# A change to a kernel

A Trainium2 kernel in raw Bass. Each change is traced through the code before it is run; then its result is given, and at the end why.

## The inputs

From the reference program:

~~~python
kernel_name = 'mk_xattn_ffn_d1_seqx_r4_a95ef8'
~~~

The reference program's inputs, by name, type and shape:

~~~text
x: float32 [8, 256, 512]
ctx_512: float32 [8, 256, 128]
L0_ffn_gate_w: float32 [512, 8]
L0_ffn_w_gate: float32 [8, 512, 352]
L0_ffn_w_up: float32 [8, 512, 352]
L0_ffn_w_down: float32 [8, 352, 512]
L0_ffn_sw_gate: float32 [512, 704]
L0_ffn_sw_up: float32 [512, 704]
L0_ffn_sw_down: float32 [704, 512]
~~~

## The kernel

This version passes the check below. Parts that the changes do not touch are left out, as marked.

~~~python
from contextlib import ExitStack
import concourse.bass as bass
from concourse import mybir
P = 128
F32 = mybir.dt.float32
F32R = mybir.dt.float32r
BF16 = mybir.dt.bfloat16
I32 = mybir.dt.int32
U32 = mybir.dt.uint32
ALU = mybir.AluOpType
ACT = mybir.ActivationFunctionType
AX_X = mybir.AxisListType.X
B, S, E = 8, 256, 512
KV, G, D = 8, 4, 16
H = KV * G
T = B * S
NT = T // P
ST = S // P
EC = E // P
HALF = KV // 2
# ... lines 21 to 24 left out
NE, TOP, HID = 8, 2, 352
SETS = 2
# ... lines 27 to 29 left out
W_COLS = DOWN_AT + HC * E
PIECES = 4
SLOT_TILES = (TOP * T) // P + NE - 1
LOOP_TILES = 4
# ... lines 34 to 40 stand in the diff
Q_RUNS = ((0, 3, 0, 1), (0, 2, 3, 1), (0, 1, 5, 1))
K_RUNS = ((0, 1, 0, 3), (1, 1, 3, 2), (2, 1, 5, 1))
ROWS = TERMS * D
ROWS_MAX = ROWS + 2
def rsqrt_newton(eng, chain, out, variance, v, t):
    chain(eng.tensor_scalar(v, variance, EPS, None, ALU.add))
    chain(eng.tensor_scalar(out.bitcast(I32), v.bitcast(I32), -0.5, RSQRT_SEED, ALU.mult, ALU.add))
    chain(eng.tensor_scalar(v, v, -0.5, None, ALU.mult))
    for _ in range(NEWTON):
        chain(eng.tensor_tensor(t, out, out, ALU.mult))
        chain(eng.tensor_tensor(t, t, v, ALU.mult))
        chain(eng.scalar_tensor_tensor(out=out, in0=t, scalar=1.5, in1=out, op0=ALU.add, op1=ALU.mult))
# ... lines 53 to 74 left out
    for s, job, away in JOBS:
# ... lines 76 to 86 left out
def attention(nc, x_res, ident, ident_bf, ln2, x, ctx512, q_scr, k_scr, xg, sh, sl, shared_src):
    mean2, rstd2 = ln2
    x_dram = x.rearrange("b (t p) e -> b p t e", p=P)
    ctx_dram = ctx512.rearrange("b (t p) e -> b p t e", p=P)
    with ExitStack() as ctx:
        def sb(name, shape, dt=F32):
            return ctx.enter_context(nc.sbuf_tensor(name, shape, dt))
        def psum(name, shape, dt=F32):
            return ctx.enter_context(nc.psum_tensor(name, shape, dt))
        def sem(name):
            return ctx.enter_context(nc.semaphore(name))
        stats = sb("stats", [P, NT, 6])
        mean_var = sb("mean_var", [P, NT, 2])
        rstd = sb("rstd", [P, NT])
        var = sb("var", [P, NT])
        newton = sb("newton", [P, NT])
# ... lines 103 to 134 left out
        ln_step = sem("ln_step")
# ... lines 136 to 162 left out
        block = ctx.enter_context(nc.Block())
# ... lines 164 to 355 left out
        def _(dve):
            done = [0]
            def chain(ins):
                done[0] += 1
                ins.then_inc(ln_step, 1)
                dve.wait_ge(ln_step, done[0])
            def statistics(t0, t1):
# ... lines 363 to 375 stand in the diff
                t = ST * b + st
                nc.vector.tensor_scalar(xn[:, st], x_res[:, bass.ds(t, 1), :].rearrange("p o c -> p (o c)"), mean_var[:, bass.ds(t, 1), 0],
                                        rstd[:, bass.ds(t, 1)], ALU.subtract, ALU.mult).then_inc(xn_ready[st], 1)
            def query_rest(b, n, st):
# ... lines 380 to 382 left out
                nc.vector.tensor_tensor(q_rest[:], job_bank(f"query_{st}", n).rearrange("p (c s) -> p c s", s=P), q_part[:, n % 2, :, 0, st * P:(st + 1) * P],
                                        ALU.subtract).then_inc(job_read[f"query_{st}"], 1)
# ... lines 385 to 437 left out
            for b in range(2):
# ... lines 439 to 444 left out
                for st in range(ST):
# ... lines 446 to 449 left out
                    if b == 0:
# ... lines 451 to 454 left out
                        nc.vector.tensor_tensor(low, q_rest[:], middle, ALU.subtract).then_inc(q_split, 1)
            key_rest(1, 1)
            for k in range(KV):
                for st in range(ST):
                    take_max(0, 0, k, st)
                if k == HALF - 1:
                    split_max(0, 0, 0)
# ... lines 462 to 502 stand in the diff
                if job.startswith("out"):
                    half, st = job_index(job)
# ... lines 505 to 507 left out
            def do_job(name, b, n):
                if not name.startswith(("max", "out")):
                    bank = job_bank(name, n)
                if name.startswith("query"):
                    st = int(name[-1])
                    pe.wait_ge(xn_ready[st], b + 1)
                    for c in range(EC):
                        last = nc.tensor.transpose(bank[:, c * P:(c + 1) * P], xn[:, st, c * P:(c + 1) * P], ident[:])
                elif name == "key":
                    pe.wait_ge(ctx_loaded[n % 2], 8 * (b - n % 2) + 16)
                    for st in range(ST):
                        last = nc.tensor.transpose(bank[:, st * P:(st + 1) * P], ctx_cur[:, n % 2, st], ident[:])
# ... lines 520 to 608 left out
class Splitter:
    def __init__(self, nc, pool, stage, high_loaded, stage_loaded, split):
        self.nc, self.pool, self.stage = nc, pool, stage
        self.high_loaded, self.stage_loaded, self.split = high_loaded, stage_loaded, split
    @staticmethod
    def part(buffer, piece):
        col, rows, chunks, width, _ = piece
        return buffer[0:rows, col:col + chunks * width].rearrange("p (c j) -> p c j", j=width)
    def staged(self, k, piece):
        _, rows, chunks, width, _ = piece
# ... lines 619 to 623 left out
    def subtract(self, k, piece, high, low):
        self.pool.wait_ge(self.high_loaded[k % PIECES], 16 * (k // PIECES) + 16)
        self.pool.wait_ge(self.stage_loaded[k % 2], 16 * (k // 2) + 16)
# ... lines 627 to 633 stand in the diff
            return ctx.enter_context(nc.sbuf_tensor(name, shape, dt))
        def psum(name, shape, dt=F32):
            return ctx.enter_context(nc.psum_tensor(name, shape, dt))
        def sem(name):
            return ctx.enter_context(nc.semaphore(name))
        GT = 4
        xn = sb("xn2", [P, 2, E])
# ... lines 641 to 689 stand in the diff
                act.wait_ge(turned, t + 1)
                nc.scalar.activation(xt[:, (nt // GT) % 2, :, (nt % GT) * P:(nt % GT + 1) * P], ps_t[:, nt % 2].rearrange("p (c s) -> p c s", s=P),
                                     ACT.Copy).then_inc(copied, 1)
            for t in range(NT):
                copy_tile(t, t)
                if t % GT == GT - 1:
                    g = t // GT
# ... lines 697 to 703 stand in the diff
            def project(g):
                pe.wait_ge(copied, GT * g + GT)
                if g >= 1:
                    pe.wait_ge(lt_ready, g)
                for c in range(EC):
                    last = nc.tensor.matmul(ps_l[:], gw[:, c], xt[:, g % 2, c], start=(c == 0), stop=(c == EC - 1))
                last.then_inc(projected, 1)
            def turn_back(g):
                pe.wait_ge(lt_ready, g + 1)
                for j in range(GT):
                    last = nc.tensor.transpose(ps_r[:, GT * g + j], lt[:, g % 2, j * P:(j + 1) * P], ident[0:NE, 0:NE])
                last.then_inc(back, 1)
            for t in range(NT):
                pe.wait_ge(xn_ready, t + 1)
                if t >= 2:
                    pe.wait_ge(copied, t - 1)
                for c in range(EC):
                    last = nc.tensor.transpose(ps_t[:, t % 2, c * P:(c + 1) * P], xn[:, t % 2, c * P:(c + 1) * P], ident[:])
                last.then_inc(turned, 1)
                if t % GT == 1 and t > GT:
                    turn_back(t // GT - 1)
                if t % GT == 0 and t >= GT:
# ... lines 726 to 735 stand in the diff
            def chain(ins):
                done[0] += 1
                ins.then_inc(step, 1)
                dve.wait_ge(step, done[0])
            for t in range(NT):
                if t >= 2:
                    dve.wait_ge(turned, t - 1)
# ... lines 743 to 805 stand in the diff
    units = SETS * t_n
    r_n = SLOT_TILES if routed else 0
    tag = "a" if routed else "b"
    with ExitStack() as ctx:
        def sb(name, shape, dt=F32):
            return ctx.enter_context(nc.sbuf_tensor(name + tag, shape, dt))
        def psum(name, shape, dt=F32):
            return ctx.enter_context(nc.psum_tensor(name + tag, shape, dt))
        def sem(name):
            return ctx.enter_context(nc.semaphore(name + tag))
        x_in = sb("x_in", [P, 2 if routed else 1, E])
# ... lines 817 to 820 left out
        if routed:
            w_high, w_low = sb("w_high", [P, 2, W_COLS], F32R), sb("w_low", [P, 2, W_COLS], F32R)
            stage = sb("stage", [P, 2, UP_AT])
            to_sort = sb("to_sort", [P, 2, E])
            token = sb("token", [P, 1])
            y_out = to_sort
# ... lines 827 to 832 stand in the diff
        x_turned, x_high_ready, x_split = sem("x_turned"), sem("x_high_ready"), sem("x_split")
        up_done, silu_done, hidden_ready = sem("up_done"), sem("silu_done"), sem("hidden_ready")
        h_turned, h_high_ready, h_split = sem("h_turned"), sem("h_high_ready"), sem("h_split")
# ... lines 836 to 841 stand in the diff
        else:
            y_loaded = [sem(f"y_loaded{i}") for i in range(2)]
            part_ready, result_ready, stored = sem("part_ready"), sem("result_ready"), [sem(f"stored{i}") for i in range(2)]
        block = ctx.enter_context(nc.Block())
        @block.sync
        def _(sp):
            if routed:
                for par in range(2):
                    sp.wait_ge(sorted_[par], 16 * TOP * NT // 2)
# ... lines 851 to 869 left out
            else:
                def store(k, par, t):
                    sp.wait_ge(result_ready, k + 1)
                    sp.dma_start(out[bass.ds(t * P, P), :], result[:, par]).then_inc(stored[par], 16)
                with sp.Fori(0, t_n) as m:
                    store(2 * m, 0, m)
                    store(2 * m + 1, 1, m + t_first)
                for par in range(2):
                    sp.wait_ge(stored[par], 16 * t_n)
        @block.gpsimd
        def _(pool):
            nc.gpsimd.memset(hidden[:, HID:], 0.0).then_inc(pad_set, 1)
            if routed:
# ... lines 883 to 906 stand in the diff
                    for k in some:
                        splitter.subtract(k, pieces[k], w_high[:, e % 2], w_low[:, e % 2])
                        if k + 2 < NE * PIECES:
                            splitter.load_stage(k + 2, pieces[k + 2])
            else:
                def gather(k, nk, par, t):
                    if nk >= 2:
                        pool.wait_ge(result_ready, k - 1)
                    for j in range(TOP):
                        pool.indirect_dma_start(out=y_in[:, par, j], out_offset=None, in_=y[:, :],
                                                in_offset=bass.IndirectOffsetOnAxis(ap=slots[:, j, t:t + 1], axis=0)).then_inc(y_loaded[par], 16)
# ... lines 918 to 923 left out
        def _(act):
            def x_part(a):
                act.wait_ge(x_turned, a + 1)
                nc.scalar.activation(x_high[:], ps_x[:], ACT.Copy).then_inc(x_high_ready, 1)
            def silu(q):
                act.wait_ge(up_done, q + 1)
                nc.scalar.activation(gated[:], ps_g[:, 0:HID], ACT.Silu).then_inc(silu_done, 1)
            def h_part(q):
                act.wait_ge(h_turned, q + 1)
                nc.scalar.activation(h_high[:], ps_h[:], ACT.Copy).then_inc(h_high_ready, 1)
            def shared_tile(m, last):
                silu(2 * m)
                h_part(2 * m)
                silu(2 * m + 1)
                if not last:
                    x_part(m + 1)
                h_part(2 * m + 1)
            x_part(0)
            with act.Fori(0, t_n - 1) as m:
                shared_tile(m, False)
            shared_tile(t_n - 1, not routed)
            if routed:
                with act.Fori(0, r_n - 1) as i:
                    silu(units + i)
                    x_part(t_n + i + 1)
                    h_part(units + i)
                silu(units + r_n - 1)
                h_part(units + r_n - 1)
        @block.vector
        def _(dve):
            def normalize(out_ap, t):
# ... lines 955 to 963 stand in the diff
            def hide(q):
                dve.wait_ge(silu_done, q + 1)
                nc.vector.tensor_tensor(hidden[:, 0:HID], ps_u[:, 0:HID], gated[:], ALU.mult).then_inc(hidden_ready, 1)
# ... lines 967 to 977 stand in the diff
                dve.wait_ge(down_done, 2 * m + 2)
                row = x_res[:, bass.ds(m + t_first, 1), :].rearrange("p o c -> p (o c)")
                nc.vector.tensor_tensor(row, row, ps_y[:], ALU.add).then_inc(y_read, 1)
            def combine(k, nk, par, m, t):
                if routed:
                    return
                dve.wait_ge(y_loaded[par], 32 * m + 32)
                if nk >= 2:
                    dve.wait_ge(stored[par], 16 * m)
                row = x_res[:, bass.ds(t, 1), :].rearrange("p o c -> p (o c)")
                nc.vector.scalar_tensor_tensor(out=result[:, par], in0=y_in[:, par, 0], scalar=weights_out[:, bass.ds(t, 1), 0], in1=row,
                                               op0=ALU.mult, op1=ALU.add).then_inc(part_ready, 1)
                dve.wait_ge(part_ready, k + 1)
                nc.vector.scalar_tensor_tensor(out=result[:, par], in0=y_in[:, par, 1], scalar=weights_out[:, bass.ds(t, 1), 1], in1=result[:, par],
                                               op0=ALU.mult, op1=ALU.add).then_inc(result_ready, 1)
# ... lines 993 to 1023 stand in the diff
                    shared_tile(m, 2)
            shared_tile(t_n - 1, t_n - 1)
            if routed:
                def copy_y(i, ni):
                    dve.wait_ge(down_done, units + i + 1)
                    if ni >= 2:
                        dve.wait_ge(y_stored[ni % 2], 8 * (i - ni % 2))
                    else:
                        dve.wait_ge(sorted_[ni], 16 * TOP * NT // 2)
# ... lines 1033 to 1051 left out
            else:
                add_shared(t_n - 1)
                dve.wait_ge(y_read, t_n)
# ... lines 1055 to 1065 stand in the diff
                if nq >= 1:
                    pe.wait_ge(hidden_ready, q)
                for bank, at in ((ps_g, 0), (ps_u, UP_AT)):
                    for c in range(EC):
                        cols = slice(at + c * HID, at + (c + 1) * HID)
                        for k, (x_part, w_part) in enumerate(((x_high, high), (x_high, low), (x_low, high))):
                            last = nc.tensor.matmul(bank[:, 0:HID], x_part[:, c], w_part(P, cols), start=(c == 0 and k == 0),
                                                    stop=(c == EC - 1 and k == 2))
                last.then_inc(up_done, 1)
            def turn_h(q, nq):
# ... lines 1076 to 1078 left out
                for c in range(HC):
                    last = nc.tensor.transpose(ps_h[:, c], hidden[:, c * P:(c + 1) * P], ident[:])
                last.then_inc(h_turned, 1)
            def down(q, high, low, first, final):
                pe.wait_ge(h_split, q + 1)
                for c in range(HC):
                    rows = P if c < HC - 1 else HID_TAIL
                    cols = slice(DOWN_AT + c * E, DOWN_AT + (c + 1) * E)
                    for k, (h_part, w_part) in enumerate(((h_high, high), (h_high, low), (h_low, high))):
                        last = nc.tensor.matmul(ps_y[:], h_part[0:rows, c], w_part(rows, cols), start=(first and c == 0 and k == 0),
                                                stop=(final and c == HC - 1 and k == 2))
                last.then_inc(down_done, 1)
            def shared(s):
# ... lines 1092 to 1107 stand in the diff
                    pe.wait_ge(y_read, m)
                down(2 * m, *shared(0), True, False)
# ... lines 1110 to 1119 stand in the diff
                return
            def planned(i):
                _, (expert, slot) = nc.values_load_multi_w_load_instructions(plan[0:1, bass.ds(i, 1), :].rearrange("p o k -> p (o k)"),
                                                                           engines=[mybir.EngineType.PE], min_val=0, max_val=NE)
# ... lines 1124 to 1136 left out
            def routed_step(i, ni):
                if ni >= 1:
                    last_tile = planned(i - 1)
                turn_routed(i + 1, ni + 1)
                if ni >= 1:
                    routed_down(i - 1, last_tile)
                else:
                    down(units - 1, *shared(1), False, True)
# ... lines 1145 to 1150 stand in the diff
            with pe.Fori(1, 1 + loops, LOOP_TILES) as i:
                for k in range(LOOP_TILES):
# ... lines 1153 to 1159 left out
def build(nc, x, ctx512, gate_w, w_gate, w_up, w_down, sw_gate, sw_up, sw_down, out):
    q_scr = nc.dram_tensor("q_scr", (B, E, TERMS, S), BF16, kind="Internal").ap()
    k_scr = nc.dram_tensor("k_scr", (B, KV * D, TERMS, S), BF16, kind="Internal").ap()
    xg = nc.dram_tensor("x_sorted", (SLOT_ROWS, E), F32, kind="Internal").ap()
    y = nc.dram_tensor("y_sorted", (SLOT_TILES * P, E), F32, kind="Internal").ap()
    with ExitStack() as ctx:
        def sb(name, shape, dt=F32):
            return ctx.enter_context(nc.sbuf_tensor(name, shape, dt))
        x_res = sb("x_res", [P, NT, E])
        ident = sb("ident", [P, P])
        ident_bf = sb("ident_bf", [P, P], BF16)
        mean2, rstd2 = sb("mean2", [P, NT]), sb("rstd2", [P, NT])
        top_w = sb("top_w", [P, NT, TOP])
        slots = sb("slots", [P, TOP, NT], U32)
# ... lines 1174 to 1183 stand in the diff
    import concourse.bacc as _bacc
    from concourse import mybir as _mybir
# ... lines 1186 to 1196 left out
~~~

## The check

Each version is built for the chip and then run in the instruction-level simulator with its race detector on. The run must end, and the outputs must be finite and agree with the reference within bounds. A version can fail by a data race, a semaphore race, a deadlock, NaN or inf, wrong values, a read of memory that it has not written, or a refusal by the build. The simulator fills memory that was never written with NaN and refuses most reads of bytes that still belong to an earlier tile.

## Change 1, to the kernel above

~~~diff
--- before.py
+++ after.py
@@ -34,7 +34,8 @@
 ZERO_TILES = -(-SLOT_TILES // B)
 SLOT_ROWS = ZERO_TILES * B * P
 NA = NT // 2
-UNITS_A = SETS * NA
+SORT_AT = 3
+SORT_TILES = NT // 4
 Q_PART = (0, 1, 2, 0, 1, 0)
 K_PART = (0, 0, 0, 1, 1, 2)
 TERMS = len(Q_PART)
@@ -363,13 +364,17 @@
                 for t in range(t0, t1):
                     nc.vector.bn_stats(stats[:, t], x_res[:, t]).then_inc(ln_step, 1)
                     done[0] += 1
+                deviations(t0, t1)
+            def deviations(t0, t1, mean_out=None, rstd_out=rstd):
                 dve.wait_ge(ln_step, done[0])
                 for t in range(t0, t1):
                     nc.vector.bn_aggr(mean_var[:, t], stats[:, t]).then_inc(ln_step, 1)
                     done[0] += 1
                 dve.wait_ge(ln_step, done[0])
                 some = slice(t0, t1)
-                rsqrt_newton(nc.vector, chain, rstd[:, some], mean_var[:, some, 1], var[:, some], newton[:, some])
+                if mean_out is not None:
+                    chain(nc.vector.tensor_copy(mean_out[:, some], mean_var[:, some, 0]))
+                rsqrt_newton(nc.vector, chain, rstd_out[:, some], mean_var[:, some, 1], var[:, some], newton[:, some])
             def normalize(b, n, st):
                 if n >= 1:
                     dve.wait_ge(job_done[f"query_{st}"], b)
@@ -462,41 +467,34 @@
                 if k == HALF:
                     max_to_rows(0, 0, 0)
             split_max(0, 0, 1)
-            def statistics_2(t0, t1):
-                for t in range(t0, t1):
-                    nc.vector.bn_aggr(mean_var[:, t], stats[:, t]).then_inc(ln_step, 1)
-                    done[0] += 1
-                dve.wait_ge(ln_step, done[0])
-                some = slice(t0, t1)
-                chain(nc.vector.tensor_copy(mean2[:, some], mean_var[:, some, 0]))
-                rsqrt_newton(nc.vector, chain, rstd2[:, some], mean_var[:, some, 1], var[:, some], newton[:, some])
             def bn_stats_2(t):
                 dve.wait_ge(added, 4 * (t // ST) + 2 + t % ST + 1)
                 nc.vector.bn_stats(stats[:, t], x_res[:, t]).then_inc(ln_step, 1)
                 done[0] += 1
             def turn(b, n):
                 for k in range(KV):
-                    if n == 0 and k == 2:
-                        statistics(4 * ST, NT)
                     if n + 2 < B and k < ST:
                         normalize(b + 2, n + 2, k)
                     for tc in range(ST):
                         if n + 1 < B:
                             take_max(b + 1, n + 1, k, tc)
                         job(2 * k + tc, b, n)
+                        if n == 0 and 4 * ST + 2 * k + tc < NT:
+                            nc.vector.bn_stats(stats[:, 4 * ST + 2 * k + tc], x_res[:, 4 * ST + 2 * k + tc]).then_inc(ln_step, 1)
+                            done[0] += 1
                         if n == B - 1 and 2 * k + tc >= 2:
                             bn_stats_2(2 * k + tc - 2)
                     if n + 1 < B and k % HALF == HALF - 1:
                         split_max(b + 1, n + 1, k // HALF)
+                if n == 0:
+                    deviations(4 * ST, NT)
             each_batch(dve, turn)
-            dve.wait_ge(ln_step, done[0])
-            statistics_2(0, NT - ST)
+            deviations(0, NT - ST, mean2, rstd2)
             for st in range(ST):
                 normalize_out(B - 1, B - 1, f"out_b{st}")
             for st in range(ST):
                 bn_stats_2(NT - ST + st)
-            dve.wait_ge(ln_step, done[0])
-            statistics_2(NT - ST, NT)
+            deviations(NT - ST, NT, mean2, rstd2)
         @block.tensor
         def _(pe):
             def bank_free(job, b):
@@ -627,7 +625,7 @@
         self.nc.gpsimd.tensor_tensor(self.part(low, piece), self.staged(k, piece), self.part(high, piece).bitcast(F32),
                                      ALU.subtract).then_inc(self.split, 1)
         self.pool.wait_ge(self.split, k + 1)
-def gating(nc, x_res, ident, gate_w, ln2, weights_out, slots, plan, ends):
+def router(nc, x_res, ident, gate_w, ln2, exps):
     mean, rstd = ln2
     with ExitStack() as ctx:
         def sb(name, shape, dt=F32):
@@ -641,49 +639,17 @@
         xt = sb("xt2", [P, 2, EC, GT * P])
         gw = sb("gw", [P, EC, NE])
         lt = sb("lt", [NE, 2, GT * P])
-        logits = sb("logits", [P, NT, NE])
-        best = sb("best", [P, NT, NE])
-        index = sb("index", [P, NT, NE], U32)
-        index_f = sb("index_f", [P, TOP, NT])
         row_max = sb("row_max", [P, NT])
-        row_sum = sb("row_sum", [P, NT])
-        expert_no = sb("expert_no", [P, NE])
-        chosen = [sb(f"chosen{k}", [P, NT, NE]) for k in range(TOP)]
-        mask = sb("mask", [P, NT, NE], BF16)
-        before = sb("before", [P, P], BF16)
-        ones = sb("ones", [P, P], BF16)
-        scan = [sb(f"scan{i}", [P, NT, NE]) for i in range(2)]
-        place = sb("place", [P, NT, NE])
-        picked = sb("picked", [P, NT, NE])
-        tiles_i = sb("tiles_i", [P, NE], I32)
-        tiles = sb("tiles", [P, NE])
-        end_sum = [sb(f"end_sum{i}", [P, NE]) for i in range(2)]
-        tile_no = sb("tile_no", [1, SLOT_TILES])
-        passed = sb("passed", [1, SLOT_TILES, NE])
-        expert_of = sb("expert_of", [1, SLOT_TILES])
-        expert_i = sb("expert_i", [1, SLOT_TILES], I32)
         ps_t = psum("ps_t", [P, 2, EC * P])
         ps_l = psum("ps_l", [NE, GT * P])
         ps_r = psum("ps_r", [P, NT, NE])
-        ps_c = psum("ps_c", [P, 2, NT * NE])
-        gw_loaded, const_set = sem("gw_loaded"), sem("const_set")
+        gw_loaded = sem("gw_loaded")
         step, xn_ready, turned, copied = sem("g_step"), sem("g_xn"), sem("g_turned"), sem("g_copied")
-        projected, lt_ready, back, probs_exp, mask_ready, counted = (sem("g_" + s) for s in ("proj", "lt", "back", "exp", "mask", "count"))
-        max_sub = sem("g_maxsub")
+        projected, lt_ready, back, max_sub, exps_ready = (sem("g_" + s) for s in ("projected", "logits_t", "back", "max_sub", "exps"))
         block = ctx.enter_context(nc.Block())
         @block.sync
         def _(sp):
             sp.dma_start(gw[:], gate_w.rearrange("(c p) e -> p c e", p=P)).then_inc(gw_loaded, 16)
-        @block.gpsimd
-        def _(pool):
-            nc.gpsimd.memset(ones[:], 1.0).then_inc(const_set, 1)
-            pool.wait_ge(const_set, 1)
-            nc.gpsimd.affine_select(out=before[:], in_=ones[:], compare_op=ALU.is_gt, fill=0.0, base=0,
-                                    pattern=[[1, P]], channel_multiplier=-1).then_inc(const_set, 1)
-            pool.wait_ge(const_set, 2)
-            nc.gpsimd.iota(expert_no[:], pattern=[[1, NE]], base=0, channel_multiplier=0, allow_small_or_imprecise_dtypes=True).then_inc(const_set, 1)
-            pool.wait_ge(const_set, 3)
-            nc.gpsimd.iota(tile_no[:], pattern=[[1, SLOT_TILES]], base=0, channel_multiplier=0, allow_small_or_imprecise_dtypes=True).then_inc(const_set, 1)
         @block.scalar
         def _(act):
             def copy_tile(t, nt):
@@ -697,7 +663,7 @@
                     act.wait_ge(projected, g + 1)
                     nc.scalar.activation(lt[:, g % 2], ps_l[:], ACT.Copy).then_inc(lt_ready, 1)
             act.wait_ge(max_sub, 1)
-            nc.scalar.activation(logits[:], logits[:], ACT.Exp).then_inc(probs_exp, 1)
+            nc.scalar.activation(exps[:], exps[:], ACT.Exp).then_inc(exps_ready, 1)
         @block.tensor
         def _(pe):
             pe.wait_ge(gw_loaded, 16)
@@ -726,10 +692,6 @@
                     project(t // GT - 1)
             project(NT // GT - 1)
             turn_back(NT // GT - 1)
-            pe.wait_ge(mask_ready, 1)
-            pe.wait_ge(const_set, 2)
-            nc.tensor.matmul(ps_c[:, 0], before[:], mask[:].rearrange("p t e -> p (t e)"), start=True, stop=True)
-            nc.tensor.matmul(ps_c[:, 1], ones[:], mask[:].rearrange("p t e -> p (t e)"), start=True, stop=True).then_inc(counted, 1)
         @block.vector
         def _(dve):
             done = [0]
@@ -743,63 +705,136 @@
                 nc.vector.tensor_scalar(xn[:, t % 2], x_res[:, t], mean[:, t:t + 1], rstd[:, t:t + 1], ALU.subtract, ALU.mult).then_inc(xn_ready, 1)
             dve.wait_ge(back, NT // GT)
             chain(nc.vector.tensor_reduce(row_max[:], ps_r[:], AX_X, ALU.max))
-            nc.vector.tensor_tensor(logits[:], ps_r[:], row_max[:].unsqueeze(2).to_broadcast([P, NT, NE]), ALU.subtract).then_inc(max_sub, 1)
-            dve.wait_ge(probs_exp, 1)
-            chain(nc.vector.tensor_reduce(row_sum[:], logits[:], AX_X, ALU.add))
-            chain(nc.vector.reciprocal(row_sum[:], row_sum[:]))
-            chain(nc.vector.tensor_tensor(logits[:], logits[:], row_sum[:].unsqueeze(2).to_broadcast([P, NT, NE]), ALU.mult))
+            nc.vector.tensor_tensor(exps[:], ps_r[:], row_max[:].unsqueeze(2).to_broadcast([P, NT, NE]), ALU.subtract).then_inc(max_sub, 1)
+class Routing:
+    STEPS = 12
+    def __init__(self, nc, region, exps, weights_out, slots, plan, ends, ps_count, sems):
+        self.nc, self.exps, self.weights_out, self.slots, self.plan, self.ends = nc, exps, weights_out, slots, plan, ends
+        self.step, self.const_set, self.mask_ready, self.counted, self.slots_ready, self.plan_ready = sems
+        self.before_tile, self.of_tile = (ps_count[:, k].rearrange("p (t e) -> p t e", e=NE) for k in range(2))
+        self.ps_count = ps_count
+        self.done = 0
+        at = 0
+        def scratch(shape, dt=F32):
+            nonlocal at
+            n = 1
+            for size in shape:
+                n *= size
+            words = n if dt != BF16 else n // 2
+            view = region[:, at:at + words].bitcast(dt)
+            at += words
+            if len(shape) == 1:
+                return view
+            return view.rearrange("p (a b) -> p a b", b=shape[1])
+        self.row_sum = scratch([NT])
+        self.best = scratch([NT, NE])
+        self.index = scratch([NT, NE], U32)
+        self.index_f = scratch([TOP, NT])
+        self.chosen = [scratch([NT, NE]) for _ in range(TOP)]
+        self.mask = scratch([NT, NE], BF16)
+        self.before = scratch([P], BF16)
+        self.ones = scratch([P], BF16)
+        self.scan = [scratch([NT, NE]) for _ in range(2)]
+        self.place = scratch([NT, NE])
+        self.picked = scratch([NT, NE])
+        self.tiles_i = scratch([NE], I32)
+        self.tiles = scratch([NE])
+        self.end_sum = [scratch([NE]) for _ in range(2)]
+        self.expert_no = scratch([NE])
+        self.tile_no = scratch([SLOT_TILES])
+        self.passed = scratch([SLOT_TILES, NE])
+        self.expert_of = scratch([SLOT_TILES])
+        self.expert_i = scratch([SLOT_TILES], I32)
+        self.kept = [scratch([E]) for _ in range(SORT_AT)]
+    def constants(self, pool):
+        nc, set_ = self.nc, self.const_set
+        nc.gpsimd.memset(self.ones, 1.0).then_inc(set_, 1)
+        pool.wait_ge(set_, 1)
+        nc.gpsimd.affine_select(out=self.before, in_=self.ones, compare_op=ALU.is_gt, fill=0.0, base=0,
+                                pattern=[[1, P]], channel_multiplier=-1).then_inc(set_, 1)
+        pool.wait_ge(set_, 2)
+        nc.gpsimd.iota(self.expert_no, pattern=[[1, NE]], base=0, channel_multiplier=0, allow_small_or_imprecise_dtypes=True).then_inc(set_, 1)
+        pool.wait_ge(set_, 3)
+        nc.gpsimd.iota(self.tile_no[0:1], pattern=[[1, SLOT_TILES]], base=0, channel_multiplier=0, allow_small_or_imprecise_dtypes=True).then_inc(set_, 1)
+        pool.wait_ge(set_, 4)
+    def count(self, pe):
+        pe.wait_ge(self.mask_ready, 1)
+        pe.wait_ge(self.const_set, 2)
+        mask = self.mask.rearrange("p t e -> p (t e)")
+        self.nc.tensor.matmul(self.ps_count[:, 0], self.before, mask, start=True, stop=True)
+        self.nc.tensor.matmul(self.ps_count[:, 1], self.ones, mask, start=True, stop=True).then_inc(self.counted, 1)
+    def running_sum(self, dve, buffers, n, doublings):
+        for d in doublings:
+            away, src, dst = 1 << d, buffers[d % 2], buffers[1 - d % 2]
+            self.note(dve, self.nc.vector.tensor_copy(dst[:, 0:away], src[:, 0:away]))
+            self.chain(dve, self.nc.vector.tensor_tensor(dst[:, away:n], src[:, away:n], src[:, 0:n - away], ALU.add))
+    def note(self, dve, ins):
+        self.done += 1
+        ins.then_inc(self.step, 1)
+    def chain(self, dve, ins):
+        self.note(dve, ins)
+        dve.wait_ge(self.step, self.done)
+    def vector_step(self, dve, k):
+        nc = self.nc
+        exps, best, index, index_f, chosen, scan, place, tiles = (self.exps, self.best, self.index, self.index_f, self.chosen,
+                                                                  self.scan, self.place, self.tiles)
+        total, end = scan[(NT.bit_length() - 1) % 2], self.end_sum[(NE.bit_length() - 1) % 2]
+        if k == 0:
+            self.chain(dve, nc.vector.tensor_reduce(self.row_sum, exps[:], AX_X, ALU.add))
+            self.chain(dve, nc.vector.reciprocal(self.row_sum, self.row_sum))
+            self.chain(dve, nc.vector.tensor_tensor(exps[:], exps[:], self.row_sum.unsqueeze(2).to_broadcast([P, NT, NE]), ALU.mult))
+        elif k == 1:
             for t in range(NT):
-                nc.vector.max(best[:, t], logits[:, t]).then_inc(step, 1)
-            done[0] += NT
-            dve.wait_ge(step, done[0])
+                self.note(dve, nc.vector.max(best[:, t], exps[:, t]))
+            dve.wait_ge(self.step, self.done)
+        elif k == 2:
             for t in range(NT):
-                nc.vector.max_index(index[:, t], best[:, t], logits[:, t]).then_inc(step, 1)
-            done[0] += NT
-            dve.wait_ge(step, done[0])
-            nc.vector.tensor_copy(weights_out[:], best[:, :, 0:TOP])
-            chain(nc.vector.tensor_copy(index_f[:], index[:, :, 0:TOP].rearrange("p t k -> p k t")))
-            dve.wait_ge(const_set, 4)
-            for k in range(TOP):
-                chain(nc.vector.tensor_tensor(chosen[k][:], expert_no[:].unsqueeze(1).to_broadcast([P, NT, NE]),
-                                              index_f[:, k].unsqueeze(2).to_broadcast([P, NT, NE]), ALU.is_equal))
-            nc.vector.tensor_tensor(mask[:], chosen[0][:], chosen[1][:], ALU.add).then_inc(mask_ready, 1)
-            dve.wait_ge(counted, 1)
-            chain(nc.vector.tensor_copy(scan[0][:], ps_c[:, 1].rearrange("p (t e) -> p t e", e=NE)))
-            away, src = 1, 0
-            while away < NT:
-                nc.vector.tensor_copy(scan[1 - src][:, 0:away], scan[src][:, 0:away]).then_inc(step, 1)
-                done[0] += 1
-                chain(nc.vector.tensor_tensor(scan[1 - src][:, away:NT], scan[src][:, away:NT], scan[src][:, 0:NT - away], ALU.add))
-                away, src = 2 * away, 1 - src
-            total = scan[src]
-            chain(nc.vector.tensor_tensor(place[:], total[:], ps_c[:, 1].rearrange("p (t e) -> p t e", e=NE), ALU.subtract))
-            chain(nc.vector.tensor_tensor(place[:], place[:], ps_c[:, 0].rearrange("p (t e) -> p t e", e=NE), ALU.add))
-            chain(nc.vector.tensor_scalar(tiles_i[:], total[:, NT - 1], float(P - 1), None, ALU.add))
-            chain(nc.vector.tensor_scalar(tiles_i[:], tiles_i[:], P.bit_length() - 1, None, ALU.logical_shift_right))
-            chain(nc.vector.tensor_copy(tiles[:], tiles_i[:]))
-            chain(nc.vector.tensor_copy(end_sum[0][:], tiles[:]))
-            away, src = 1, 0
-            while away < NE:
-                nc.vector.tensor_copy(end_sum[1 - src][:, 0:away], end_sum[src][:, 0:away]).then_inc(step, 1)
-                done[0] += 1
-                chain(nc.vector.tensor_tensor(end_sum[1 - src][:, away:NE], end_sum[src][:, away:NE], end_sum[src][:, 0:NE - away], ALU.add))
-                away, src = 2 * away, 1 - src
-            end = end_sum[src]
-            chain(nc.vector.tensor_tensor(tiles[:], end[:], tiles[:], ALU.subtract))
-            chain(nc.vector.tensor_scalar(tiles[:], tiles[:], float(P), None, ALU.mult))
-            chain(nc.vector.tensor_tensor(place[:], place[:], tiles[:].unsqueeze(1).to_broadcast([P, NT, NE]), ALU.add))
-            for k in range(TOP):
-                chain(nc.vector.tensor_tensor(picked[:], place[:], chosen[k][:], ALU.mult))
-                chain(nc.vector.tensor_reduce(index_f[:, k], picked[:], AX_X, ALU.add))
-            chain(nc.vector.tensor_copy(slots[:], index_f[:]))
-            chain(nc.vector.tensor_tensor(passed[:], tile_no[:].unsqueeze(2).to_broadcast([1, SLOT_TILES, NE]),
-                                          end[0:1].unsqueeze(1).to_broadcast([1, SLOT_TILES, NE]), ALU.is_ge))
-            chain(nc.vector.tensor_reduce(expert_of[:], passed[:], AX_X, ALU.add))
-            chain(nc.vector.tensor_scalar(expert_i[:], expert_of[:], float(NE - 1), None, ALU.min))
-            chain(nc.vector.tensor_copy(plan[:, 0:SLOT_TILES, 0], expert_i[:]))
-            chain(nc.vector.tensor_scalar(plan[:, 0:SLOT_TILES, 1], expert_i[:], 1, None, ALU.bitwise_and))
-            chain(nc.vector.tensor_copy(ends[:], end[0:1]))
-def feed_forward(nc, tiles, routed, x_res, ident, ln2, shared_w, slots, plan, ends, xg, y, out, weights_out, expert_w):
+                self.note(dve, nc.vector.max_index(index[:, t], best[:, t], exps[:, t]))
+            dve.wait_ge(self.step, self.done)
+        elif k == 3:
+            self.note(dve, nc.vector.tensor_copy(self.weights_out[:], best[:, :, 0:TOP]))
+            self.chain(dve, nc.vector.tensor_copy(index_f, index[:, :, 0:TOP].rearrange("p t k -> p k t")))
+            dve.wait_ge(self.const_set, 4)
+            for c in range(TOP):
+                self.chain(dve, nc.vector.tensor_tensor(chosen[c], self.expert_no.unsqueeze(1).to_broadcast([P, NT, NE]),
+                                                        index_f[:, c].unsqueeze(2).to_broadcast([P, NT, NE]), ALU.is_equal))
+            nc.vector.tensor_tensor(self.mask, chosen[0], chosen[1], ALU.add).then_inc(self.mask_ready, 1)
+        elif k == 4:
+            dve.wait_ge(self.counted, 1)
+            self.chain(dve, nc.vector.tensor_copy(scan[0], self.of_tile))
+            self.running_sum(dve, scan, NT, (0, 1))
+        elif k == 5:
+            self.running_sum(dve, scan, NT, range(2, NT.bit_length() - 1))
+        elif k == 6:
+            self.chain(dve, nc.vector.tensor_tensor(place, total, self.of_tile, ALU.subtract))
+            self.chain(dve, nc.vector.tensor_tensor(place, place, self.before_tile, ALU.add))
+            self.chain(dve, nc.vector.tensor_scalar(self.tiles_i, total[:, NT - 1], float(P - 1), None, ALU.add))
+            self.chain(dve, nc.vector.tensor_scalar(self.tiles_i, self.tiles_i, P.bit_length() - 1, None, ALU.logical_shift_right))
+            self.chain(dve, nc.vector.tensor_copy(tiles, self.tiles_i))
+        elif k == 7:
+            self.chain(dve, nc.vector.tensor_copy(self.end_sum[0], tiles))
+            self.running_sum(dve, self.end_sum, NE, range(NE.bit_length() - 1))
+        elif k == 8:
+            self.chain(dve, nc.vector.tensor_tensor(tiles, end, tiles, ALU.subtract))
+            self.chain(dve, nc.vector.tensor_scalar(tiles, tiles, float(P), None, ALU.mult))
+            self.chain(dve, nc.vector.tensor_tensor(place, place, tiles.unsqueeze(1).to_broadcast([P, NT, NE]), ALU.add))
+        elif k == 9:
+            for c in range(TOP):
+                self.chain(dve, nc.vector.tensor_tensor(self.picked, place, chosen[c], ALU.mult))
+                self.chain(dve, nc.vector.tensor_reduce(index_f[:, c], self.picked, AX_X, ALU.add))
+            nc.vector.tensor_copy(self.slots[:], index_f).then_inc(self.slots_ready, 1)
+        elif k == 10:
+            passed, expert_of, expert_i = (a[0:1] for a in (self.passed, self.expert_of, self.expert_i))
+            self.chain(dve, nc.vector.tensor_tensor(passed, self.tile_no[0:1].unsqueeze(2).to_broadcast([1, SLOT_TILES, NE]),
+                                                    end[0:1].unsqueeze(1).to_broadcast([1, SLOT_TILES, NE]), ALU.is_ge))
+            self.chain(dve, nc.vector.tensor_reduce(expert_of, passed, AX_X, ALU.add))
+            self.chain(dve, nc.vector.tensor_scalar(expert_i, expert_of, float(NE - 1), None, ALU.min))
+        else:
+            plan, expert_i = self.plan, self.expert_i[0:1]
+            nc.vector.tensor_copy(plan[:, 0:SLOT_TILES, 0], expert_i).then_inc(self.plan_ready, 1)
+            nc.vector.tensor_scalar(plan[:, 0:SLOT_TILES, 1], expert_i, 1, None, ALU.bitwise_and).then_inc(self.plan_ready, 1)
+            nc.vector.tensor_copy(self.ends[:], end[0:1]).then_inc(self.plan_ready, 1)
+def feed_forward(nc, tiles, routed, exps, x_res, ident, ln2, shared_w, slots, plan, ends, xg, y, out, weights_out, expert_w):
     mean, rstd = ln2
     sh, sl = shared_w
     t_first, t_n = tiles
@@ -827,6 +862,8 @@
         else:
             y_in = sb("y_in", [P, 2, TOP, E])
             result = sb("result", [P, 2, E])
+        def tokens(nm):
+            return routing.kept[nm] if routed and nm < SORT_AT else x_in[:, 0]
         ps_x, ps_g, ps_u = psum("ps_x", [P, EC, P]), psum("ps_g", [P, 512]), psum("ps_u", [P, 512])
         ps_h, ps_y = psum("ps_h", [P, HC, P]), psum("ps_y", [P, E])
         x_normed, x_loaded = sem("x_normed"), [sem(f"x_loaded{i}") for i in range(2)]
@@ -836,6 +873,10 @@
         down_done, y_read = sem("down_done"), sem("y_read")
         pad_set = sem("pad_set")
         if routed:
+            ps_count = psum("ps_count", [P, 2, NT * NE])
+            slots_ready, plan_ready = sem("slots_ready"), sem("plan_ready")
+            sems = tuple(sem(name) for name in ("routing_step", "const_set", "mask_ready", "counted")) + (slots_ready, plan_ready)
+            routing = Routing(nc, w_low[:, 1].bitcast(F32), exps, weights_out, slots, plan, ends, ps_count, sems)
             sort_ready, sorted_ = sem("sort_ready"), [sem(f"sorted{i}") for i in range(2)]
             high_loaded, stage_loaded, weights_split = [sem(f"high_loaded{i}") for i in range(PIECES)], [sem(f"stage_loaded{i}") for i in range(2)], sem("weights_split")
             y_stored, buffer_free = [sem(f"y_stored{i}") for i in range(2)], sem("buffer_free")
@@ -883,24 +924,36 @@
                 pool.wait_ge(pad_set, 1)
                 nc.gpsimd.memset(token[:], 0.0).then_inc(pad_set, 1)
                 pool.wait_ge(pad_set, 2)
+                routing.constants(pool)
+                pool.wait_ge(slots_ready, 1)
                 def scatter(t, par):
-                    pool.wait_ge(sort_ready, t + 1)
+                    if t < SORT_AT:
+                        pool.wait_ge(x_normed, t + 1)
+                    else:
+                        pool.wait_ge(sort_ready, t - SORT_AT + 1)
+                    tile = routing.kept[t] if t < SORT_AT else to_sort[:, par]
                     for k in range(TOP):
                         pool.indirect_dma_start(out=xg[:, :], out_offset=bass.IndirectOffsetOnAxis(ap=slots[:, k, t:t + 1], axis=0),
-                                                in_=to_sort[:, par], in_offset=None).then_inc(sorted_[par], 16)
+                                                in_=tile, in_offset=None).then_inc(sorted_[par], 16)
                 for t in range(NT):
                     scatter(t, t % 2)
                 g, u, d = expert_w
+                pool.wait_ge(plan_ready, 3)
                 splitter = Splitter(nc, pool, stage, high_loaded, stage_loaded, weights_split)
                 pieces = [piece for e in range(NE) for piece in weight_pieces(g[e], u[e], d[e])]
                 for k in range(2):
                     splitter.load_stage(k, pieces[k])
                 for e in range(NE):
+                    if e == 1:
+                        for par in range(2):
+                            pool.wait_ge(sorted_[par], 16 * TOP * NT // 2)
+                        pool.wait_ge(plan_ready, 3)
                     if e >= 2:
                         end = pool.value_load(ends[0:1, e - 2:e - 1], min_val=0, max_val=SLOT_TILES)
                         pool.wait_ge(down_done, end + units)
+                    if e >= 1:
                         nc.gpsimd.tensor_tensor(token[:], token[:], token[:], ALU.add).then_inc(buffer_free, 1)
-                        pool.wait_ge(buffer_free, e - 1)
+                        pool.wait_ge(buffer_free, e)
                     some = range(PIECES * e, PIECES * e + PIECES)
                     for k in some:
                         splitter.load_high(k, pieces[k], w_high[:, e % 2])
@@ -955,9 +1008,9 @@
                 return nc.vector.tensor_scalar(out_ap, x_res[:, bass.ds(t, 1), :].rearrange("p o c -> p (o c)"), mean[:, bass.ds(t, 1)],
                                                rstd[:, bass.ds(t, 1)], ALU.subtract, ALU.mult)
             def x_norm(m, nm):
-                if nm >= 1:
+                if nm > (SORT_AT if routed else 0):
                     dve.wait_ge(x_turned, m)
-                normalize(x_in[:, 0], m + t_first).then_inc(x_normed, 1)
+                normalize(tokens(nm), m + t_first).then_inc(x_normed, 1)
             def x_part(a):
                 dve.wait_ge(x_high_ready, a + 1)
                 nc.vector.tensor_tensor(x_low[:], ps_x[:], x_high[:].bitcast(F32), ALU.subtract).then_inc(x_split, 1)
@@ -967,11 +1020,16 @@
             def h_part(q):
                 dve.wait_ge(h_high_ready, q + 1)
                 nc.vector.tensor_tensor(h_low[:], ps_h[:], h_high[:].bitcast(F32), ALU.subtract).then_inc(h_split, 1)
-            def to_scatter(m, nm, k):
-                if not routed or nm >= NT // 4:
+            def beside(m, nm, k):
+                if not routed or nm >= SORT_AT + SORT_TILES:
                     return
-                t, nt, par = 4 * m + k, 4 * nm + k, k % 2
-                if nt >= 2:
+                if nm < SORT_AT:
+                    routing.vector_step(dve, 4 * nm + k)
+                    return
+                t, nt, par = 4 * (m - SORT_AT) + k, 4 * (nm - SORT_AT) + k, k % 2
+                if nt < SORT_AT:
+                    return
+                if nt >= SORT_AT + 1:
                     dve.wait_ge(sorted_[par], 16 * (t - par))
                 normalize(to_sort[:, par], t).then_inc(sort_ready, 1)
             def add_shared(m):
@@ -993,31 +1051,33 @@
             def shared_tile(m, nm):
                 last = nm == t_n - 1
                 hide(2 * m)
-                to_scatter(m, nm, 0)
+                beside(m, nm, 0)
                 if not last:
-                    x_norm(m + 1, 1)
+                    x_norm(m + 1, nm + 1)
                 if nm >= 1:
                     add_shared(m - 1)
                 h_part(2 * m)
-                to_scatter(m, nm, 1)
+                beside(m, nm, 1)
                 if nm >= 1 and not routed:
                     dve.wait_ge(y_read, m)
                     combine(2 * m - 1, nm, 1, m - 1, m - 1 + t_first)
                 hide(2 * m + 1)
-                to_scatter(m, nm, 2)
+                beside(m, nm, 2)
                 if routed or not last:
                     x_part(m + 1)
                 h_part(2 * m + 1)
-                to_scatter(m, nm, 3)
+                beside(m, nm, 3)
                 combine(2 * m, 2 * nm, 0, m, m)
             x_norm(0, 0)
             x_part(0)
             shared_tile(0, 0)
             if routed:
-                with dve.Fori(1, NT // 4) as m:
-                    shared_tile(m, 1)
-                with dve.Fori(NT // 4, t_n - 1) as m:
-                    shared_tile(m, NT // 4)
+                for m in range(1, SORT_AT + 1):
+                    shared_tile(m, m)
+                with dve.Fori(SORT_AT + 1, SORT_AT + SORT_TILES) as m:
+                    shared_tile(m, SORT_AT + 1)
+                for m in range(SORT_AT + SORT_TILES, t_n - 1):
+                    shared_tile(m, m)
             else:
                 shared_tile(1, 1)
                 with dve.Fori(2, t_n - 1) as m:
@@ -1055,11 +1115,11 @@
                 combine(2 * t_n - 1, 2, 1, t_n - 1, t_n - 1 + t_first)
         @block.tensor
         def _(pe):
-            def turn_x(a, na, buffer=0):
+            def turn_x(a, na, source):
                 if na >= 1:
                     pe.wait_ge(x_split, a)
                 for c in range(EC):
-                    last = nc.tensor.transpose(ps_x[:, c], x_in[:, buffer, c * P:(c + 1) * P], ident[:])
+                    last = nc.tensor.transpose(ps_x[:, c], source[:, c * P:(c + 1) * P], ident[:])
                 last.then_inc(x_turned, 1)
             def up(q, nq, a, high, low):
                 pe.wait_ge(x_split, a + 1)
@@ -1092,16 +1152,18 @@
                 return (lambda rows, cols: sh[0:rows, s, cols]), (lambda rows, cols: sl[0:rows, s, cols])
             def turn_routed(i, ni):
                 pe.wait_ge(x_loaded[ni % 2], 8 * (i - ni % 2) + 16)
-                turn_x(t_n + i, 1, 1 - ni % 2)
+                turn_x(t_n + i, 1, x_in[:, 1 - ni % 2])
             def shared_tile(m, nm, last):
                 up(2 * m, nm, m, *shared(0))
+                if routed and nm == 1:
+                    routing.count(pe)
                 if nm >= 1:
                     down(2 * m - 1, *shared(1), False, True)
                 turn_h(2 * m, nm)
                 up(2 * m + 1, 1, m, *shared(1))
                 if not last:
                     pe.wait_ge(x_normed, m + 2)
-                    turn_x(m + 1, 1)
+                    turn_x(m + 1, 1, tokens(nm + 1))
                 elif routed:
                     turn_routed(0, 0)
                 if nm >= 1:
@@ -1110,10 +1172,11 @@
                 turn_h(2 * m + 1, 1)
             pe.wait_ge(pad_set, 1)
             pe.wait_ge(x_normed, 1)
-            turn_x(0, 0)
+            turn_x(0, 0, tokens(0))
             shared_tile(0, 0, False)
-            with pe.Fori(1, t_n - 1) as m:
-                shared_tile(m, 1, False)
+            shared_tile(1, 1, False)
+            with pe.Fori(2, t_n - 1) as m:
+                shared_tile(m, 2, False)
             shared_tile(t_n - 1, 1, True)
             if not routed:
                 down(units - 1, *shared(1), False, True)
@@ -1145,6 +1208,7 @@
                 next_tile = planned(i + 1)
                 turn_h(units + i, 1)
                 routed_up(i + 1, next_tile)
+            pe.wait_ge(plan_ready, 3)
             routed_up(0, planned(0))
             routed_step(0, 0)
             loops = (r_n - 2) // LOOP_TILES * LOOP_TILES
@@ -1174,10 +1238,11 @@
         plan, ends = sb("plan", [1, SLOT_TILES + LOOP_TILES, 2], I32), sb("ends", [1, NE], I32)
         sh, sl = sb("shared_high", [P, SETS, W_COLS], F32R), sb("shared_low", [P, SETS, W_COLS], F32R)
         attention(nc, x_res, ident, ident_bf, (mean2, rstd2), x, ctx512, q_scr, k_scr, xg, sh, sl, (sw_gate, sw_up, sw_down))
-        gating(nc, x_res, ident, gate_w, (mean2, rstd2), top_w, slots, plan, ends)
-        feed_forward(nc, (0, NA), True, x_res, ident, (mean2, rstd2), (sh, sl), slots, plan, ends, xg, y, None, top_w, (w_gate, w_up, w_down))
-        feed_forward(nc, (NA, NT - NA), False, x_res, ident, (mean2, rstd2), (sh, sl), slots, plan, ends, xg, y,
-                     out.rearrange("b s e -> (b s) e"), top_w, None)
+        exps = sb("exps", [P, NT, NE])
+        router(nc, x_res, ident, gate_w, (mean2, rstd2), exps)
+        common = (x_res, ident, (mean2, rstd2), (sh, sl), slots, plan, ends, xg, y)
+        feed_forward(nc, (0, NA), True, exps, *common, None, top_w, (w_gate, w_up, w_down))
+        feed_forward(nc, (NA, NT - NA), False, None, *common, out.rearrange("b s e -> (b s) e"), top_w, None)
 _INS = ["x", "ctx_512", "L0_ffn_gate_w", "L0_ffn_w_gate", "L0_ffn_w_up", "L0_ffn_w_down", "L0_ffn_sw_gate", "L0_ffn_sw_up", "L0_ffn_sw_down"]
 def kernel(**inputs):
     import numpy as _np
~~~

### Trace

**Step 1. The hunks, in order.**
- Constants: `UNITS_A` goes; `SORT_AT = 3` and `SORT_TILES = NT // 4` = 4 arrive.
- Attention statistics: `deviations` is split from `statistics`. `bn_stats` of tiles 8 to 15 moves beside the jobs of batch 0. Touches `stats`, `mean_var`, `ln_step`.
- `gating` becomes `router`: it leaves exponentials in `exps`, and most SBUF buffers, `ps_c` and the Pool block go.
- `Routing` (12 vector steps, constants, count) places its scratch in `w_low[:, 1]`.
- `feed_forward`: `tokens`, `ps_count`, `slots_ready`, `plan_ready` and `routing` are new.
- Pool: constants, a wait on `slots_ready`, scatter from `kept` for t < 3, and new waits at e == 1.
- DVE: `x_norm` uses `tokens`; `beside` replaces `to_scatter`; the loops are peeled.
- PE: `turn_x` takes a source; `routing.count(pe)` runs where `nm == 1`; tile 1 is peeled; a `plan_ready` wait is added.
- `build`: `exps` is allocated and the calls change.

**Step 2. Does the scratch fit?** NT = 16, NE = 8, SLOT_TILES = 32 + 7 = 39. In words: row_sum 16, best 128 (144), index 128 (272), index_f 32 (304), chosen 256 (560), mask 64 (624), before 64 (688), ones 64 (752), scan 256 (1008), place and picked 256 (1264), tiles_i and tiles 16 (1280), end_sum 16 (1296), expert_no 8 (1304), tile_no 39 (1343), passed 312 (1655), expert_of and expert_i 78 (1733), kept 1536 (3269). With EC·HID = 1408 per up matrix and three 512-wide down chunks, `W_COLS` would be about 2816 + 1536 = 4352; the line giving `DOWN_AT` is left out. Room remains, and mask, before and ones occupy words 560 to 751.

**Step 3. PSUM.** `ps_count` is [128, 2, 128] fp32, 1 KiB, beside ps_x, ps_g, ps_u, ps_h and ps_y: six banks at most of eight. Each matmul in `count` is a whole group with `start=True`. The Trainium skill's PSUM page says the second clears the bank's bits and not its data, so the first result stands.

**Step 4. Vector steps, first trips.** At nm = 0 the DVE runs steps 0 to 3. Step 3 waits `const_set` 4, which `constants` supplies after `pad_set` 2, with no dependence on DVE. It ends with `mask_ready`. PE in tile 0 runs up(0), turn_h(0), up(1), turn_x(1), turn_h(1); none waits for the mask. In tile 1 it runs up(2), then `count`. DVE in tile 1 runs hide(2), then step 4 waits `counted` 1. PE reaches that from up(2) and the mask, so no cycle forms. Step 9 raises `slots_ready`; step 11 raises `plan_ready` to 3. The `note` increments are counted in `done`, so each later `chain` covers them.

**Step 5. `kept` and `x_in`.** x_norm(0..2) write `kept[0..2]`. x_norm(3) first writes `x_in[:, 0]`, with no wait needed. x_norm(4, 4) waits `x_turned` 4, which is the turn of tile 3. On PE, tile 0 turns `tokens(1)`, tile 1 turns `tokens(2)`, and the loop from m = 2 with nm = 2 turns `tokens(3)`, which is `x_in[:, 0]`. The sources match.

**Step 6. The scatter counts.** In `beside` at nm = 3, t runs 0 to 3 and only t = 3 is normalised; nm = 4 to 6 gives t = 4 to 15. Pool waits `sort_ready` t − 2: t = 3 needs 1. For t = 4, `sorted_[0]` must reach 64: tiles 0 and 2 at 32 each. For t = 5, `sorted_[1]` must reach 64 from tiles 1 and 3. These agree.

**Step 7. Who releases `w_low[:, 1]` to expert 1?** Pool at e == 1 waits both `sorted_` at 256 and `plan_ready` 3; `subtract` for k = 4 to 7 then writes `w_low[:, 1]`. Question: is every reader of the scratch finished by then? The DVE steps end in `plan_ready`. The scatters out of `kept` are in `sorted_`. PE's turns of `kept[0..2]` precede `x_turned` 3, which ACT and DVE consume before tile 3's sort. The `count` of tile 1 raises `counted`, which DVE consumes in step 4. All of those are covered.

**Step 8. Is `count` issued only once?** The guard is `if routed and nm == 1: routing.count(pe)`. PE calls `shared_tile(0, 0, False)`, `shared_tile(1, 1, False)`, the loop with nm = 2, and then `shared_tile(t_n - 1, 1, True)`. That last call also passes nm = 1. With t_n = NA = 8, tile 7 runs up(14) and then a second `count`. Its waits, `mask_ready` 1 and `const_set` 2, were met long before. It reads `self.before`, `self.mask` and `self.ones`, words 560 to 751 of `w_low[:, 1]`, and writes `ps_count` again.

**Step 9. Is that second read ordered with Pool's writes?** The last `sort_ready` comes from DVE at tile 6, k = 3, after x_part(7) and h_part(13). PE's tile 7 starts from `x_split` 8, raised by x_part(7), which precedes that sort. Up to that second `count`, PE waits on nothing that Pool raises after expert 1's subtraction. In the other direction, Pool waits `down_done` only for `e >= 2`; at e == 1 it waits `sorted_`, `plan_ready`, `buffer_free` and `weights_split` (both its own), and the DMA semaphores `high_loaded` and `stage_loaded`. None is raised by PE's tile 7. The gate/up weight pieces of expert 1 cover the low columns of the buffer, so words 560 to 751 are rewritten (the exact cut of `weight_pieces` is left out, but expert 1 needs all its up columns). Nothing orders PE's read before Pool's write or after it.

**Step 10. Does the second count do other harm?** `counted` goes to 2, but its only wait is for 1 and is past. DVE's reads of `ps_count` in steps 4 and 6 are followed by `x_split` increments that PE waits for, so the rewrite of the bank is ordered. The results are never read again, so values do not change; the race remains.

**Step 11. Remaining places.** PE and Pool both wait `plan_ready` 3 before loading `plan` and `ends`. With e = 1, `buffer_free` reaches 1 and the wait is for 1; e = 2 gives 2. `exps` is written by the router's DVE and ACT before its block ends. In attention, tiles 8 to 15 get `bn_stats` from k = 0, where `statistics` ran at k = 2; the wait for the loads of those tiles is in left-out lines and stays undecided. `done` counts every added increment before `deviations` waits.

**Step 12. Weighing.** Slots, counts and space hold. The firm fault is the repeated `count` in PE's tile 7, reading scratch that Pool overwrites with expert 1's low weights and with no semaphore between. It is unordered on every schedule, and the unused result hides it from values. The forecast is a data race on `w_low[:, 1]`.

Verdict before the run: it fails with a data race (chance of passing: 7 in 100).

### Result

The version failed with a data race.

~~~text
RaceCondition: Single-core race (core 0)
WRITE(w_lowa) without proper synchronization with prior op READ(w_lowa) which is PE instruction #2171, but this WRITE is only synchronized with PE instructions through #2145.
Prior Instruction I-5873 :  PE Matmult out=[dt.float32@ps_counta_set+128:[[256, 128], [1, 128]]] in=[dt.bfloat16@w_lowa_set+9824:[[17408, 128], [1, 128]], dt.bfloat16@w_lowa_set+10080:[[17408, 128], [1, 128]]] start_tensor_calc=True stop_tensor_calc=True tile_size=(128, 128) tile_position=(0, 0)  update:S[counteda]++1
Current Instruction I-4870 :  PL TensorTensor wait:S[stage_loaded0a]>=48 out=[dt.float32r@w_lowa_set+4352:[[8704, 128], [1, 1408]]] in=[dt.float32@stagea_set:[[2816, 128], [1, 1408]], dt.float32@w_higha_set+4352:[[8704, 128], [1, 1408]]] op=AluOpType.subtract  update:S[weights_splita]++1
~~~

## Trying a fix

Step 8 found the repeated `count`; step 9 found it unordered. PE instruction #2171, at `w_lowa_set+9824` and `+10080`, is its read; PL I-4870 is the subtraction over 1408 columns. The repair must restrict the guard to tile 1; another Pool wait would only protect an unused result.

~~~diff
--- before.py
+++ after.py
@@ -1156,5 +1156,5 @@
             def shared_tile(m, nm, last):
                 up(2 * m, nm, m, *shared(0))
-                if routed and nm == 1:
+                if routed and nm == 1 and not last:
                     routing.count(pe)
                 if nm >= 1:
~~~

The last tile passes `last` as True, so only the peeled tile 1 issues `count`. Its matmuls precede `counted` 1, DVE's step 4 and then `plan_ready` 3, for which Pool waits before it overwrites the scratch. No wait needs `counted` 2, so removing the second count starves nothing. A later race hidden by this failure, in the left-out loads or stores, remains possible but unlikely, since the other buffer counts agree. Chance of passing: 91 in 100.

The patched version passed the check.

The pass confirms that tile 1's single `count` is ordered before Pool's refill. "The repair must restrict the guard to tile 1" is too strong: operand buffers outside `w_low[:, 1]` would also end the race, but leave a useless count. The one-line patch cures the fault for the check, adds no wait, and gives up neither an overlap nor a part of the change; it was not run on a chip.

## Why change 1 failed

The rule that decides the case is in the message: a write needs an order with an earlier read of the same bytes, even when nobody uses what that read produced. Before the change, `gating` counted once, from buffers of its own that no weights entered. By the code a chip's values would survive (not run): the second result in `ps_count` is never read, and the `counted` wait is already past.

On a chip. Only the checker objects to this; by the code and the pages no harm to the result on a chip follows (not run).

The trace in hindsight. Steps 8 and 9 decided it, and both hold. The message settles step 2's `W_COLS` of 4352 (a row pitch of 17408 bf16 elements over two halves) and step 9's doubt about which columns are rewritten: 0 to 1407 cover 560 to 751.

Step 4 is false in its list "up(0), turn_h(0), up(1), turn_x(1), turn_h(1)": `down(2 * m, *shared(0), True, False)` runs down(0) before turn_h(1); no cycle follows from it. Step 6's "nm = 4 to 6" should be m = 4 to 6, since that loop passes nm = 4 throughout; the tiles 4 to 15 are right.

Step 11 rested on left-out lines for the loads of tiles 8 to 15; the patched version keeps those lines and passes the check.

To carry over. When scratch is laid inside a buffer that another engine fills later, list every call that meets the guard of each reader, peeled last trips with a reused index argument included, and find the semaphore that orders the last read before the first refill.
